# A change to a kernel

A Trainium2 kernel in raw Bass. Each change is traced through the code before it is run; then its result is given, and at the end why.

## The inputs

From the reference program:

~~~python
kernel_name = 'mk_perceiver_d1_seqx_r4_670a15'
~~~

The reference program's inputs, by name, type and shape:

~~~text
x: float32 [4, 256, 256]
ctx_1024: float32 [4, 4096, 256]
L0_xattn_w1_w: float32 [256, 256]
L0_xattn_w1_b: float32 [256]
L0_xattn_w2_w: float32 [256, 512]
L0_xattn_w2_b: float32 [256]
L0_attn_q_w: float32 [256, 256]
L0_attn_q_b: float32 [256]
L0_attn_k_w: float32 [256, 256]
L0_attn_k_b: float32 [256]
L0_attn_v_w: float32 [256, 256]
L0_attn_v_b: float32 [256]
L0_attn_o_w: float32 [256, 256]
L0_attn_o_b: float32 [256]
L0_ffn_gate_w: float32 [8, 256]
L0_ffn_wg: float32 [8, 1024, 256]
L0_ffn_wu: float32 [8, 1024, 256]
L0_ffn_wd: float32 [8, 256, 1024]
~~~

## The kernel

This version passes the check below. Parts that the changes do not touch are left out, as marked.

~~~python
import concourse.bass as bass
from concourse import mybir
from contextlib import ExitStack
# ... lines 4 to 9 stand in the diff
P = 128
BATCH, NTOK, D = 4, 256, 256
KEYS = 4096
TOK = BATCH * NTOK
TILES = TOK // P
TPB = NTOK // P
DUOS = TILES // 2
DC = D // P
KT = KEYS // P
BANK = 512
TPG = BANK // P
CHUNKS = KEYS // BANK
PIECES = KEYS // BANK
PAIR = 2
PAIRS = KT // PAIR
HEADS, DH, WIN = 16, 16, 64
HPC = P // DH
# ... lines 27 to 34 stand in the diff
NMAT = 3
MATGROUPS = MAT // BANK
SLOT_TILES = (TOK * TOPK + E * (P - 1)) // P
SLOTS = SLOT_TILES * P
ROW = D + 2
RESULTS = TOK * TOPK
WARM = 8
EPS = 1e-5
LOWEST = -3.0e38
MASKED = -1.0e30
FIRST = 1
# ... lines 46 to 49 left out
WAITING = BESIDE * CHUNKS // MATGROUPS
GPB_ACT = GPB - MATGROUPS
def perceiver(nc, x, ctx, w1_w, w1_b, w2_w, w2_b, q_w, q_b, k_w, k_b, v_w, v_b, o_w, o_b,
              gate_w, wg, wu, wd, out):
    stack = ExitStack()
    with stack:
        def sb(name, cols, dt=F32):
            return stack.enter_context(nc.sbuf_tensor(name, [P, cols], dt))
        def sem(name):
            return stack.enter_context(nc.semaphore(name))
# ... lines 60 to 62 left out
        region_a = sb("region_a", 2 * KT * D)
        region_s = sb("region_s", TPB * KEYS)
        region_w = sb("region_w", 4 * MAT)
        def cut(region, widths):
            at, parts = 0, []
            for w in widths:
                parts.append(region[:, at:at + w])
                at += w
            assert at <= region.shape[1], (at, region.shape)
            return parts
        ctx_sb = [region_a[:, n * KT * D:(n + 1) * KT * D].rearrange("p (t d) -> p t d", t=KT) for n in range(2)]
        scores = [region_s[:, n * KEYS:(n + 1) * KEYS] for n in range(TPB)]
        w_nat0, w_nat1, w_turn0, w_turn1 = cut(region_w, [MAT] * 4)
        w_nat, w_turn = [w_nat0, w_nat1], [w_turn0, w_turn1]
        xn_f, xnT_f, w1T_f, w1_nat, w2_nat, q_nat, k_nat, v_nat, o_nat = cut(
            region_s, [TILES * D, DC * TOK, DC * D, DC * D, DC * 2 * D, DC * D, DC * D, DC * D, DC * D])
# ... lines 79 to 95 stand in the diff
        rows = [r.rearrange("p (t d) -> p t d", t=TILES) for r in (rows0, rows1)]
        x3n = rows[0][:, :, 0:D]
        x3nT = x3nT_f.rearrange("p (c n) -> p c n", c=DC)
        hid = [x3nT_f[:, n * INNER:(n + 1) * INNER] for n in range(2)]
        xg0, xg1, hidT0, hidT1, yt0, yt1, silu0, silu1 = cut(region_w, [ROW] * 2 + [INNER] * 2 + [D] * 2 + [INNER] * 2)
        xg, hidT, yt, silu = [xg0, xg1], [hidT0, hidT1], [yt0, yt1], [silu0, silu1]
        y_f = region_a[:, 0:2 * TILES * D]
# ... lines 103 to 105 left out
        bfT_t = sb("bfT", DC * TOK)
        bfT = bfT_t[:, :].rearrange("p (c n) -> p c n", c=DC)
        def two_parts(name, cols):
            return [stack.enter_context(nc.sbuf_tensor(f"{name}_{part}", [P, cols], F32R)) for part in ("high", "low")]
# ... lines 110 to 113 left out
        bf_hi, bf_lo = [t[:, 2 * DC * BANK:].rearrange("p (n c k) -> p n c k", n=2, c=DC) for t in wide_parts]
# ... lines 115 to 120 left out
        vwT = sb("vwT", DC * D)[:, :].rearrange("p (c n) -> p c n", c=DC)
        owT = sb("owT", DC * D)[:, :].rearrange("p (c n) -> p c n", c=DC)
        gwT = sb("gwT", DC * E)[:, :].rearrange("p (c e) -> p c e", c=DC)
        ident = sb("ident", P)
# ... lines 125 to 131 stand in the diff
        qbc = sb("qb_cols", DC)
        kbc = sb("kb_cols", DC)
        b2r = sb("b2_rows", D)
        vbr = sb("vb_rows", D)
# ... lines 136 to 141 left out
        cmax = sb("chunk_max", TPB * CHUNKS)[:, :].rearrange("p (t c) -> p t c", t=TPB)
        nmax = sb("neg_max", TPB)
        lpart = sb("piece_sums", TPB * PIECES)[:, :].rearrange("p (t c) -> p t c", t=TPB)
# ... lines 145 to 153 stand in the diff
        ties = ties_f.rearrange("p (t e f) -> p t e f", t=TILES, e=E)
        lower_i = sb("lower_i", E * E)[:, :].rearrange("p (e f) -> p e f", e=E)
        place = sb("place", TILES * E)[:, :].rearrange("p (t e) -> p t e", t=TILES)
# ... lines 157 to 169 left out
        before = sb("chosen_before", TILES * E)[:, :].rearrange("p (t e) -> p t e", t=TILES)
# ... lines 171 to 174 left out
        first = sb("first_tile", E)
# ... lines 176 to 179 left out
        psum = stack.enter_context(nc.psum_tensor("psum", [P, 8 * BANK], F32))
        bank = [psum[:, n * BANK:(n + 1) * BANK] for n in range(8)]
# ... lines 182 to 187 left out
        ctx_loaded = [[sem(f"ctx_loaded{n}_{q}") for q in range(4)] for n in range(2)]
        w_loaded = [sem(f"w_loaded{n}") for n in range(2)]
        w_stored = [sem(f"w_stored{n}") for n in range(2)]
# ... lines 191 to 197 left out
        scores_done, scores_out = sem("scores_done"), sem("scores_out")
        max_ready, exp_done = sem("max_ready"), sem("exp_done")
        probs_turned, probsT_high, probsT_ready = sem("probs_turned"), sem("probsT_high"), sem("probsT_ready")
        pv_done = sem("pv_done")
        w_turned, w_out, waiting_out = sem("w_turned"), sem("w_out"), sem("waiting_out")
        oT_ready = sem("oT_ready")
# ... lines 204 to 212 stand in the diff
        p3_done, p3_act = sem("p3_done"), sem("p3_act")
        lm_ready, gate_exp = sem("lm_ready"), sem("gate_exp_done")
        chosen_ready, counts_done, ranks_done = sem("chosen_ready"), sem("counts_done"), sem("ranks_done")
# ... lines 216 to 226 left out
        hid_turned, hidT_ready = sem("hid_turned"), sem("hidT_ready")
        y_done, y_ready = sem("y_done"), sem("y_ready")
        y_stored = [sem(f"y_stored{n}") for n in range(2)]
# ... lines 230 to 237 stand in the diff
                 (k_nat.rearrange("p (c n) -> p c n", c=DC), k_w.rearrange("(c p) n -> p c n", p=P)),
                 (v_nat.rearrange("p (c n) -> p c n", c=DC), v_w.rearrange("(c p) n -> p c n", p=P)),
                 (o_nat.rearrange("p (c n) -> p c n", c=DC), o_w.rearrange("(c p) n -> p c n", p=P))]
        biases = [(vbr[:, :], v_b.rearrange("(a n) -> a n", a=1).broadcast_to([P, D])),
                  (obr[:, :], o_b.rearrange("(a n) -> a n", a=1).broadcast_to([P, D]))]
        for c in range(DC):
            biases.append((gwT[:, c, :], gate_w[:, c * P:(c + 1) * P].rearrange("e p -> p e")))
        biases += [(cols[:, :], b.rearrange("(c p) -> p c", p=P)) for cols, b in ((qbc, q_b), (kbc, k_b))]
# ... lines 246 to 248 left out
        def _(sp):
# ... lines 250 to 253 left out
            with nc.allow_non_contiguous_dma(reason="a small column, once"):
                for (dst, src), loaded in zip(small, [w1_loaded, b1_loaded, w2_loaded, b2_loaded] + [small_loaded] * (len(small) - 4)):
                    sp.dma_start(dst, src).then_inc(loaded, 16)
            def load_ctx(b, n, quarters):
                src = ctx[bass.ds(b, 1)].rearrange("a (p t) d -> p (a t) d", p=P)
                for q in quarters:
                    t = slice(q * KT // 4, (q + 1) * KT // 4)
                    sp.dma_start(ctx_sb[n][:, t, :], src[:, t, :]).then_inc(ctx_loaded[n][q], 16)
            def load_piece(b, k):
                e = b * EPB + k // NMAT
                m = k % NMAT
                if m < 2:
                    src = (wg, wu)[m][bass.ds(e, 1)].rearrange("a (c p) n -> p (a c) n", p=P)
                    dst = w_nat[k % 2].rearrange("p (c n) -> p c n", c=IC)
                else:
                    src = wd[bass.ds(e, 1)].rearrange("a (c p) n -> p (a c) n", p=P)
                    dst = w_nat[k % 2].rearrange("p (c n) -> p c n", c=DC)
                sp.dma_start(dst, src).then_inc(w_loaded[k % 2], 16)
            def store_piece(b, k):
# ... lines 273 to 276 left out
                else:
                    sp.wait_ge(w_out, b * GPB_ACT + (k + 1 - (k > WAITING)) * MATGROUPS + FIRST)
                sp.dma_start(wt_dram[bass.ds(e, 1), :, m * MAT:(m + 1) * MAT].rearrange("a p n -> p (a n)"),
                             w_turn[k % 2]).then_inc(w_stored[k % 2], 16)
# ... lines 281 to 356 left out
        def _(pool):
            for room in rooms:
                pool.sem_inc(room, FIRST)
            nc.gpsimd.memset(zeros, 0.0).then_inc(consts, 1)
# ... lines 361 to 364 left out
            nc.gpsimd.memset(ident[:, :], 0.0).then_inc(pool_step, 1)
            nc.gpsimd.memset(mask[0][:, :], 0.0).then_inc(pool_step, 1)
            nc.gpsimd.memset(mask[1][:, :], 0.0).then_inc(pool_step, 1)
            nc.gpsimd.memset(head_rows[:, :], 1.0).then_inc(pool_step, 1)
# ... lines 369 to 380 left out
            for t in range(TPB):
                nc.gpsimd.affine_select(out=mask[t][:, :], in_=mask[t][:, :], compare_op=ALU.is_ge, fill=MASKED, base=t * P - KEY0[t],
                                        pattern=[[-1, SEEN[t]]], channel_multiplier=1).then_inc(pool_step, 1)
            nc.gpsimd.affine_select(out=head_rows[:, :], in_=head_rows[:, :], compare_op=ALU.is_ge, fill=0.0, base=0,
                                    pattern=[[-DH, HPC]], channel_multiplier=1).then_inc(pool_step, 1)
            pool.wait_ge(pool_step, 8)
            for t in range(TPB):
                nc.gpsimd.affine_select(out=mask[t][:, :], in_=mask[t][:, :], compare_op=ALU.is_ge, fill=MASKED, base=WIN - t * P + KEY0[t],
                                        pattern=[[1, SEEN[t]]], channel_multiplier=-1).then_inc(consts, 1)
# ... lines 390 to 395 stand in the diff
                    b = i * 2 + n
                    if n == 0:
                        pool.wait_ge(scores_done, i * (2 * TPB * CHUNKS) + FIRST)
                        for m in range(2):
                            nc.gpsimd.tensor_copy(bf_hi[:, m], bfT[:, :, bass.ds(i * (2 * NTOK) + m * NTOK, NTOK)]).then_inc(queries_high, 1)
                    for g in range(0, PAIRS, 2):
                        if g == 0:
                            pool.wait_ge(scores_done, b * (TPB * CHUNKS) + TPB * CHUNKS + FIRST)
                            for q in range(4):
                                pool.wait_ge(ctx_loaded[n][q], i * 16 + 16)
                        elif g >= 4:
                            pool.wait_ge(pv_done, b * PAIRS + g - 3 + FIRST)
                        if g == 0 or g >= 4:
                            nc.gpsimd.tensor_tensor(pool_pause[:, g:g + 1], zeros[:, 0:1], zeros[:, 0:1], ALU.add)
                        nc.gpsimd.tensor_copy(val_hi[:, g % 4], ctx_sb[n][:, g * PAIR:(g + 1) * PAIR, :]).then_inc(val_high[0], 1)
            pool.wait_ge(pv_done, BATCH * PAIRS + FIRST)
# ... lines 412 to 451 stand in the diff
            pool.wait_ge(rows_ready, TOPK + 2)
            pool.wait_ge(probs_written, TOPK)
            pool.wait_ge(zero_stored, 16)
            for n in range(TOPK):
                pool.wait_ge(slots_ready, n + 1)
                for t in range(TILES):
                    pool.indirect_dma_start(
                        out=xg_dram, out_offset=bass.IndirectOffsetOnAxis(ap=slot[n][:, t:t + 1], axis=0),
                        in_=rows[n][:, t, :], in_offset=None).then_inc(scattered[n], 16)
            def store_results(j, n, before):
# ... lines 462 to 466 left out
                nc.gpsimd.tensor_tensor(pool_pause[:, 0:1], zeros[:, 0:1], zeros[:, 0:1], ALU.add).then_inc(paused, 1)
# ... lines 468 to 477 left out
        def _(act):
            def deviation(k, s):
                two = slice(2 * s, 2 * s + 2)
                act.wait_ge(var_ready, k * DUOS + s + 1)
                nc.scalar.activation(sd[:, two], mv[:, two, 1], ACT.Sqrt, bias=eps_c[:, :]).then_inc(sd_ready, 1)
            def turned_norm(k, dst, banks, done, at, out):
                deviation(k, 0)
                for s in range(DUOS):
                    if s + 1 < DUOS:
                        deviation(k, s + 1)
                    act.wait_ge(done, at + s)
                    copy(dst[:, :, 2 * s * P:(2 * s + 2) * P], bank[banks[s]].rearrange("p (c n) -> p c n", c=DC)).then_inc(out, 1)
            def copy(dst, src):
                return nc.scalar.activation(dst, src, ACT.Copy)
# ... lines 492 to 500 left out
            for s in range(4):
                act.wait_ge(setup_done, 8 + s)
                kc, half = s // 2, s % 2
                nc.scalar.activation(bfT[:, kc, half * BANK:(half + 1) * BANK], bank[(2, 7, 0, 1)[s]], ACT.Identity,
                                     bias=b1c[:, kc:kc + 1], scale=float(D) ** -0.5).then_inc(setup_act, 1)
# ... lines 506 to 509 left out
            with act.Fori(0, BATCH // 2) as i:
                for n in range(2):
                    b = i * 2 + n
                    def expert_out(g):
                        k = g // MATGROUPS
                        if g % MATGROUPS == 0:
                            act.wait_ge(w_stored[k % 2], b * (16 * PPB // 2) + 16 * (k // 2) + FIRST)
                        act.wait_ge(w_turned, b * GPB + g + 1 + FIRST)
                        copy(w_turn[k % 2][:, (g % MATGROUPS) * BANK:(g % MATGROUPS + 1) * BANK], bank[4 + g % 2]).then_inc(w_out, 1)
                    def ctx_out(ch):
                        for c in range(DC):
                            act.wait_ge(ctx_turned, b * (CHUNKS * DC) + (ch * DC + c + 1))
                            if c == 0 and ch < 2:
                                act.wait_ge(pv_done, b * PAIRS + FIRST)
                            elif c == 0:
                                act.wait_ge(scores_done, b * (CHUNKS * TPB) + (ch - 1) * TPB + FIRST)
                            copy(ctxT_hi[:, ch % 2, c, :], bank[c]).then_inc(ctxT_high, 1)
                    def probs(k):
                        for t in range(TPB):
                            part = scores[t][:, k * (KEYS // PIECES):(k + 1) * (KEYS // PIECES)]
                            nc.scalar.activation(part, part, ACT.Exp, bias=nmax[:, t:t + 1],
                                                 accum_out=lpart[:, t, k:k + 1]).then_inc(exp_done, 1)
                    def values_high(g):
                        if g >= 4:
                            act.wait_ge(pv_done, b * PAIRS + g - 3 + FIRST)
                        copy(val_hi[:, g % 4], ctx_sb[n][:, g * PAIR:(g + 1) * PAIR, :]).then_inc(val_high[1], 1)
# ... lines 536 to 541 left out
                    act.wait_ge(max_ready, b * TPB + TPB)
                    act.wait_ge(x1_ready, b + FIRST)
                    probs(0)
                    values_high(1)
                    for g in range(PAIRS):
                        act.wait_ge(probs_turned, b * PAIRS + g + 1 + FIRST)
                        act.wait_ge(pv_done, b * PAIRS + max(g - 1, 0) + FIRST)
                        copy(pT_hi[:, g % 2], bank[g % 2].rearrange("p (k n) -> p k n", k=PAIR)).then_inc(probsT_high, 1)
                        if g % 2 == 0 and g // 2 + 1 < PIECES:
                            probs(g // 2 + 1)
                        elif g % 2 == 1 and g + 2 < PAIRS:
                            values_high(g + 2)
                    for g in range(BESIDE * CHUNKS + MATGROUPS, GPB):
# ... lines 555 to 582 stand in the diff
                copy(rows[1][:, t, 0:D], x3n[:, t, :]).then_inc(rows_ready, 1)
            act.wait_ge(lm_ready, 1)
            nc.scalar.activation(ex, ex, ACT.Exp).then_inc(gate_exp, 1)
            nc.scalar.activation(act_pause[:, :], zeros[:, 0:1], ACT.Silu)
            def group_of(n, g):
                return w_up[n].rearrange("p (m c n) -> p m c n", m=2, c=DC)[:, g // 2, :, g % 2 * BANK:(g % 2 + 1) * BANK]
            def high(n, g):
                copy(w_hi[:, g % 3], group_of(n, g)).then_inc(high_ready, 1)
            def tile_step(j, n, first=False, last=False):
# ... lines 592 to 595 left out
                nc.scalar.activation(silu[n][:, 0:BANK], bank[0], ACT.Silu).then_inc(silu_ready, 1)
                act.wait_ge(g_done, j * 2 + 2)
                nc.scalar.activation(silu[n][:, BANK:INNER], bank[1], ACT.Silu).then_inc(silu_ready, 1)
# ... lines 599 to 605 left out
            def tile_hidT(j, n):
                for half in range(2):
                    act.wait_ge(hid_turned, j * 2 + half + 1)
                    copy(hidT[n][:, half * BANK:(half + 1) * BANK], bank[4 + half]).then_inc(hidT_ready, 1)
# ... lines 610 to 620 left out
        def _(dve):
            step = [0]
            def then(ins):
                step[0] += 1
                ins.then_inc(dve_step, 1)
                dve.wait_ge(dve_step, step[0])
# ... lines 627 to 649 left out
            for s in range(4):
                dve.wait_ge(setup_done, 12 + s)
                part = xr[:, 2 * s:2 * s + 2, :]
# ... lines 653 to 659 left out
            with dve.Fori(0, BATCH // 2) as i:
                for n in range(2):
# ... lines 662 to 677 left out
                    for ch in range(CHUNKS):
                        if ch + 1 < CHUNKS:
                            ctx_low(ch + 1)
                        for t in range(TPB):
                            dve.wait_ge(scores_done, b * (CHUNKS * TPB) + (ch * TPB + t + 1) + FIRST)
                            nc.vector.tensor_scalar(scores[t][:, ch * BANK:(ch + 1) * BANK], bank[2 + t], 1.0, LOWEST, ALU.mult, ALU.max,
                                                    accum_out=cmax[:, t, ch:ch + 1]).then_inc(scores_out, 1)
# ... lines 685 to 687 left out
                    def waiting_piece(g):
                        if g == 0:
                            dve.wait_ge(w_stored[WAITING % 2], b * (16 * PPB // 2) + 16 * (WAITING // 2) + FIRST)
                        at = WAITING * MATGROUPS + g
                        dve.wait_ge(w_turned, b * GPB + at + 1 + FIRST)
                        nc.vector.tensor_copy(w_turn[WAITING % 2][:, g * BANK:(g + 1) * BANK], bank[4 + at % 2]).then_inc(waiting_out, 1)
                    def values_low(g):
                        dve.wait_ge(val_high[g % 2], b * (PAIRS // 2) + g // 2 + 1)
                        nc.vector.tensor_tensor(val_lo[:, g % 4], ctx_sb[n][:, g * PAIR:(g + 1) * PAIR, :], val_hi[:, g % 4].bitcast(F32),
                                                ALU.subtract).then_inc(val_ready, 1)
                    def probs_low(g):
                        dve.wait_ge(probsT_high, b * PAIRS + g + 1)
                        nc.vector.tensor_tensor(pT_lo[:, g % 2], bank[g % 2].rearrange("p (k n) -> p k n", k=PAIR), pT_hi[:, g % 2].bitcast(F32),
                                                ALU.subtract).then_inc(probsT_ready, 1)
# ... lines 702 to 712 left out
                    dve.wait_ge(exp_done, b * (TPB * PIECES) + TPB * PIECES)
                    then_b(nc.vector.tensor_reduce(lsum[:, :], lpart, axis=X_AXIS, op=ALU.add), 1)
                    then_b(nc.vector.reciprocal(linv[:, :], lsum[:, :]), 2)
                    dve.wait_ge(pv_done, b * PAIRS + PAIRS + FIRST)
# ... lines 717 to 720 left out
                    for t in range(TPB):
                        part = xr[:, bass.ds(b * TPB + t, 1), :].rearrange("p a d -> p (a d)")
                        last = nc.vector.scalar_tensor_tensor(out=part, in0=bank[6][:, t * D:(t + 1) * D], scalar=linv[:, t:t + 1], in1=part,
                                                              op0=ALU.mult, op1=ALU.add)
                    last.then_inc(x1_ready, 1)
            step[0] += BATCH * PER
            dve.wait_ge(x1_ready, BATCH + FIRST)
            dve.wait_ge(probs_turned, BATCH * PAIRS + FIRST)
            layer_norm(1, x2n, lambda s: None)
# ... lines 730 to 791 stand in the diff
                then(nc.vector.tensor_tensor(part, part, bank[s].rearrange("p (t d) -> p t d", t=2), ALU.add))
            layer_norm(2, x3n, output)
            dve.wait_ge(p3_done, 5)
            then(nc.vector.tensor_copy(lo, bank[4][:, 0:TILES * E].rearrange("p (t e) -> p t e", t=TILES)))
            def over_e(col):
                return col.rearrange("p (t a) -> p t a", a=1).broadcast_to([P, TILES, E])
            then(nc.vector.tensor_reduce(lmax[:, :], lo, axis=X_AXIS, op=ALU.max))
            nc.vector.tensor_tensor(ex, lo, over_e(lmax[:, :]), ALU.subtract).then_inc(lm_ready, 1)
            other = lo.rearrange("p t (a f) -> p t a f", a=1).broadcast_to([P, TILES, E, E])
            own = lo.rearrange("p t (e a) -> p t e a", a=1).broadcast_to([P, TILES, E, E])
            nc.vector.tensor_tensor(above, other, own, ALU.is_gt)
# ... lines 803 to 808 left out
            nc.vector.tensor_scalar(chosen, place, float(TOPK) - 0.5, None, ALU.is_lt).then_inc(chosen_ready, 1)
# ... lines 810 to 814 left out
            nc.vector.tensor_reduce(csum[:, :], chosen.rearrange("p t e -> p e t"), axis=X_AXIS, op=ALU.add).then_inc(sums_ready, 1)
# ... lines 816 to 825 left out
            for n in range(TOPK):
                nc.vector.tensor_tensor(rows[n][:, :, D], psel[n][:, :], ginv[:, :], ALU.mult).then_inc(probs_written, 1)
# ... lines 828 to 856 left out
            def tile_hid(j, n):
                for half in range(2):
                    dve.wait_ge(silu_ready, j * 2 + half + 1)
                    dve.wait_ge(u_done, j * 2 + half + 1)
                    cols = slice(half * BANK, (half + 1) * BANK)
# ... lines 862 to 899 left out
        def _(pe):
# ... lines 901 to 924 left out
            for s in range(4):
                kc, half = s // 2, s % 2
# ... lines 927 to 944 left out
            with pe.Fori(0, BATCH // 2) as i:
                for n in range(2):
# ... lines 947 to 969 left out
                    def turn_expert(g):
# ... lines 971 to 977 left out
                        for q in range(TPG):
                            if k % NMAT < 2:
                                src = w_nat[k % 2].rearrange("p (c n) -> p c n", c=IC)[:, TPG * (gq % 2) + q, (gq // 2) * P:(gq // 2 + 1) * P]
                            else:
                                ic = 2 * gq + q // 2
                                src = w_nat[k % 2].rearrange("p (c n) -> p c n", c=DC)[:, q % 2, ic * P:(ic + 1) * P]
# ... lines 984 to 994 left out
                    def turn_probs(g):
# ... lines 996 to 1001 left out
                        for k in range(PAIR):
                            for t in range(TPB):
                                at = k * NTOK + t * P
                                last = turn(bank[g % 2][:, at:at + P], scores[t][:, (g * PAIR + k) * P:(g * PAIR + k + 1) * P])
                        last.then_inc(probs_turned, 1)
                    def weigh(g):
                        pe.wait_ge(val_ready, b * PAIRS + g + 1)
                        pe.wait_ge(probsT_ready, b * PAIRS + g + 1 + FIRST)
                        if g == 0:
                            pe.wait_ge(x1_ready, b + FIRST)
# ... lines 1012 to 1017 left out
                        last.then_inc(pv_done, 1)
# ... lines 1019 to 1031 left out
            pe.wait_ge(x1_ready, BATCH + FIRST)
            pe.wait_ge(w_out, BATCH * GPB_ACT + FIRST)
            def project(s):
                half, w, hc = s // (2 * DC), (qwT, kwT)[s // DC % 2], s % DC
                if s >= 4:
                    pe.wait_ge(p2_act, s - 3)
                for c in range(DC):
                    last = nc.tensor.matmul(bank[(4 + s) % 8], w[:, c, hc * P:(hc + 1) * P], x2nT[:, c, half * BANK:(half + 1) * BANK],
                                            start=c == 0, stop=c == DC - 1)
                last.then_inc(proj_done, 1)
            for s in range(DUOS):
                turn_two(1, s, x2n, bank[s]).then_inc(p2_done, 1)
                if s >= 1:
                    pe.wait_ge(p2_act, 2)
                    project(s - 1)
            pe.wait_ge(p2_act, 4)
# ... lines 1048 to 1109 stand in the diff
                        last = nc.tensor.matmul(bank[s][:, t * D:(t + 1) * D], headsT[:, c, (2 * s + t) * P:(2 * s + t + 1) * P],
                                                owT[:, c, :], start=c == 0, stop=c == DC - 1)
                last.then_inc(p2c_done, 1)
# ... lines 1113 to 1138 left out
            def turn_hid(j, n):
# ... lines 1140 to 1142 left out
                for half in range(2):
                    for k in range(TPG):
                        at = (half * TPG + k) * P
                        last = turn(bank[4 + half][:, k * P:(k + 1) * P], hid[n][:, at:at + P])
                    last.then_inc(hid_turned, 1)
            def tile_up(j, n):
                for g in range(2 * DC):
# ... lines 1150 to 1156 left out
                    for c in range(DC):
                        cols = slice(c * P, (c + 1) * P)
# ... lines 1159 to 1165 left out
            def tile_down(j, n, arrived):
# ... lines 1167 to 1169 left out
                for ic in range(IC):
                    if ic % TPG == 0:
                        pe.wait_ge(hidT_ready, j * 2 + ic // TPG + 1)
                    at = ic * D
# ... lines 1174 to 1212 left out
~~~

## The check

Each version is built for the chip and then run in the instruction-level simulator with its race detector on. The run must end, and the outputs must be finite and agree with the reference within bounds. A version can fail by a data race, a semaphore race, a deadlock, NaN or inf, wrong values, a read of memory that it has not written, or a refusal by the build. The simulator fills memory that was never written with NaN and refuses most reads of bytes that still belong to an earlier tile.

## Change 1, to the kernel above

~~~diff
--- before.py
+++ after.py
@@ -4,6 +4,7 @@
 F32 = mybir.dt.float32
 F32R = mybir.dt.float32r
 I32 = mybir.dt.int32
+BF16 = mybir.dt.bfloat16
 ALU = mybir.AluOpType
 ACT = mybir.ActivationFunctionType
 X_AXIS = mybir.AxisListType.X
@@ -27,8 +28,13 @@
 SEEN = [P, P + WIN]
 KEY0 = [0, P - WIN]
 UNITS = [(t, hc) for t in range(2) for hc in range(DC)]
-GROUPS = [HPC * (t + 1) // 4 for t, _ in UNITS]
-GROUP0 = [sum(GROUPS[:u]) for u in range(len(UNITS))]
+QUAD = 32
+QUADS = P // QUAD
+SIDES = 2
+GROUPS = [SIDES * (t + 1) for t, _ in UNITS]
+WORK = [(b, u) for b in range(BATCH) for u in range(len(UNITS))]
+LOOK = 3
+GROUP0 = [sum(GROUPS[v] for _, v in WORK[:n]) for n in range(len(WORK) + 1)]
 E, INNER, TOPK = 8, 1024, 2
 IC = INNER // P
 MAT = D * INNER // P
@@ -79,17 +85,16 @@
         xn = xn_f.rearrange("p (t d) -> p t d", t=TILES)
         xnT = xnT_f.rearrange("p (c n) -> p c n", c=DC)
         w1T = w1T_f.rearrange("p (c n) -> p c n", c=DC)
-        qT_f, kT_f, v_f, x2nT_f, sl0, sl1, sl2, sl3 = cut(region_a, [DC * TOK] * 4 + [HPC * P] * 2 + [HPC * NTOK] * 2)
-        qT, kT, x2nT = [r.rearrange("p (c n) -> p c n", c=DC) for r in (qT_f, kT_f, x2nT_f)]
-        v_tok = v_f.rearrange("p (t d) -> p t d", t=TILES)
+        qT_f, k_side_f, x2nT_f, sl0, sl1, sl2, sl3 = cut(region_a, [DC * TOK, SIDES * DC * TOK, DC * TOK] + [HPC * P] * 2 + [HPC * NTOK] * 2)
+        qT, x2nT = [r.rearrange("p (c n) -> p c n", c=DC) for r in (qT_f, x2nT_f)]
+        k_side = k_side_f.rearrange("p (a c n) -> p a c n", a=SIDES, c=DC)
         local = [s.rearrange("p (h k) -> p h k", h=HPC) for s in (sl0, sl1, sl2, sl3)]
         x2n_f, pT_f, _, headsT_f = cut(region_s, [TILES * D, 4 * BANK, DC * TOK, DC * TOK])
         pT = pT_f.rearrange("p (r k n) -> p r k n", r=4, k=TPG)
         x2n = x2n_f.rearrange("p (t d) -> p t d", t=TILES)
-        q_own0, q_own1, v_own_f = cut(region_w, [HPC * P, HPC * P, TPB * DC * HPC * (P + DH)])
+        v_wide_f, = cut(region_w, [TILES * HEADS * QUAD])
+        v_wide = v_wide_f.rearrange("p (t h n) -> p t h n", t=TILES, h=HEADS)
         headsT = headsT_f.rearrange("p (c n) -> p c n", c=DC)
-        q_own = [s.rearrange("p (h n) -> p h n", h=HPC) for s in (q_own0, q_own1)]
-        v_own = v_own_f.rearrange("p (t c n) -> p t c n", t=TPB, c=DC)
         w_up = [region_a[:, n * 2 * MAT:(n + 1) * 2 * MAT] for n in range(2)]
         w_down = [region_a[:, (4 + n) * MAT:(5 + n) * MAT] for n in range(2)]
         rows0, rows1, x3nT_f = cut(region_s, [TILES * ROW] * 2 + [DC * TOK])
@@ -125,7 +130,10 @@
         no_row = sb("no_row", ROW)
         zeros = no_row[:, 0:D + 1]
         mask = [sb(f"mask{t}", SEEN[t]) for t in range(TPB)]
+        ident_b = sb("ident_bf16", P, BF16)
+        mask_b = [sb(f"mask{t}_bf16", SIDES * SEEN[t], BF16) for t in range(TPB)]
         head_rows = sb("head_rows", HPC)
+        side = sb("side_rows", SIDES)
         earlier = sb("earlier", P)
         ones = sb("ones", P)
         b1c = sb("b1_cols", DC)
@@ -145,9 +153,10 @@
         lsum = sb("sums", TPB)
         linv = sb("inv_sums", TPB)
         oT = sb("cross_outT", DC * NTOK)[:, :].rearrange("p (c n) -> p c n", c=DC)
-        hmax, hbias, hsum, hinv = [sb(name, len(UNITS) * HPC)[:, :].rearrange("p (u h) -> p u h", u=len(UNITS))
-                                   for name in ("head_max", "head_bias", "head_sum", "head_inv")]
-        pause, act_pause, pool_pause = sb("pause", 1), sb("act_pause", 1), sb("pool_pause", PAIRS)
+        hmax, hsum, hinv = [sb(name, len(UNITS) * HPC)[:, :].rearrange("p (u h) -> p u h", u=len(UNITS))
+                            for name in ("head_max", "head_sum", "head_inv")]
+        pause, kb_even = sb("pause", 1), sb("kb_even", DC)
+        act_pause, pool_pause = sb("act_pause", 1), sb("pool_pause", PAIRS)
         lo = sb("logits", TILES * E)[:, :].rearrange("p (t e) -> p t e", t=TILES)
         above_f, ties_f, cmp23_f = cut(region_w[:, 4 * MAT - 2048:4 * MAT], [TILES * E * E] * 2 + [SLOT_TILES * (E - 1)])
         above = above_f.rearrange("p (t e f) -> p t e f", t=TILES, e=E)
@@ -204,9 +213,9 @@
         fused_done, x1_ready = sem("fused_done"), sem("x1_ready")
         p2_done, proj_done, p2_act, p2_dve = sem("p2_done"), sem("proj_done"), sem("p2_act"), sem("p2_dve")
         zeroed = sem("zeroed")
-        q_ready, v_ready = sem("q_ready"), sem("v_ready")
-        local_done, row_max, bias_ready, local_exp = sem("local_done"), sem("row_max"), sem("bias_ready"), sem("local_exp")
-        inv_ready, normed = sem("inv_ready"), sem("normed")
+        masks_ready, sides_ready, k_odd = sem("masks_ready"), sem("sides_ready"), sem("k_odd")
+        local_done, row_max, less_max, local_exp = sem("local_done"), sem("row_max"), sem("less_max"), sem("local_exp")
+        row_sum, inv_ready, normed = sem("row_sum"), sem("inv_ready"), sem("normed")
         local_turned, localT_ready, localpv_done = sem("local_turned"), sem("localT_ready"), sem("localpv_done")
         heads_ready = sem("heads_ready")
         p2c_done = sem("p2c_done")
@@ -230,8 +239,18 @@
         y_loaded = [sem(f"y_loaded{n}") for n in range(TILES)]
         paused = sem("paused")
         out_ready, out_stored = sem("out_ready"), sem("out_stored")
-        rooms = [w_turned, pv_done, scores_done, local_done, localpv_done, probs_turned, *w_stored, local_turned,
-                 probsT_ready, scores_out, w_out, x1_ready, row_max, localT_ready, heads_ready]
+        rooms = [w_turned, pv_done, scores_done, probs_turned, *w_stored, probsT_ready, scores_out, w_out, x1_ready]
+        def seen_scores(u):
+            t = UNITS[u][0]
+            return psum[:, 0:QUADS * BANK].rearrange("p (j n) -> p j n", j=QUADS)[:, :, 0:SIDES * SEEN[t]].rearrange(
+                "p j (a k) -> p j a k", a=SIDES)
+        def seen_local(u):
+            t = UNITS[u][0]
+            return local[u][:, :, KEY0[t]:KEY0[t] + SEEN[t]]
+        def by_quad(part):
+            return part.rearrange("p (j a) k -> p j a k", a=SIDES)
+        def over_keys(cols, u):
+            return cols.rearrange("p (h a) -> p h a", a=1).broadcast_to([P, HPC, SEEN[UNITS[u][0]]])
         small = [(w1_nat.rearrange("p (c n) -> p c n", c=DC), w1_w.rearrange("(c p) n -> p c n", p=P)),
                  (w2_nat.rearrange("p (c n) -> p c n", c=DC), w2_w.rearrange("(c p) n -> p c n", p=P)),
                  (q_nat.rearrange("p (c n) -> p c n", c=DC), q_w.rearrange("(c p) n -> p c n", p=P)),
@@ -390,6 +409,10 @@
             nc.gpsimd.affine_select(out=head_rows[:, :], in_=head_rows[:, :], compare_op=ALU.is_ge, fill=0.0, base=DH - 1,
                                     pattern=[[DH, HPC]], channel_multiplier=-1).then_inc(consts, 1)
             pool.wait_ge(consts, N_CONST)
+            nc.gpsimd.tensor_copy(ident_b[:, :], ident[:, :]).then_inc(masks_ready, 1)
+            for t in range(TPB):
+                nc.gpsimd.tensor_copy(mask_b[t][:, :].rearrange("p (a k) -> p a k", a=SIDES),
+                                      mask[t][:, :].rearrange("p (a k) -> p a k", a=1).broadcast_to([P, SIDES, SEEN[t]])).then_inc(masks_ready, 1)
             pool.wait_ge(setup_act, 11)
             with pool.Fori(0, BATCH // 2) as i:
                 for n in range(2):
@@ -412,40 +435,15 @@
             pool.wait_ge(w_turned, BATCH * GPB + FIRST)
             for n in range(2):
                 pool.wait_ge(w_stored[n], 16 * E * NMAT // 2 + FIRST)
-            nc.gpsimd.memset(v_own_f, 0.0).then_inc(zeroed, 1)
+            nc.gpsimd.memset(v_wide_f, 0.0).then_inc(zeroed, 1)
             for hc in range(DC):
                 nc.gpsimd.memset(local[DC + hc][:, :, 0:KEY0[1]], 0.0).then_inc(zeroed, 1)
             pool.dma_start(xg_dram.rearrange("(t p) d -> p t d", p=P),
                            no_row[:, :].rearrange("p (a d) -> p a d", a=1).broadcast_to([P, SLOT_TILES, ROW])).then_inc(zero_stored, 16)
-            pool.wait_ge(p2_act, 4 + DC)
-            def local_queries(b, u):
-                t, hc = UNITS[u]
-                src = qT[:, hc, bass.ds(b * NTOK + t * P, P)].rearrange("p (a n) -> p a n", a=1).broadcast_to([P, HPC, P])
-                own = head_rows[:, :].rearrange("p (h a) -> p h a", a=1).broadcast_to([P, HPC, P])
-                nc.gpsimd.tensor_tensor(q_own[u % 2], src, own, ALU.mult).then_inc(q_ready, 1)
-            def local_norm(b, u):
-                t = UNITS[u][0]
-                pool.wait_ge(inv_ready, b * len(UNITS) + u + 1)
-                part = local[u][:, :, KEY0[t]:KEY0[t] + SEEN[t]]
-                nc.gpsimd.tensor_tensor(part, part, hinv[:, u, :].rearrange("p (h a) -> p h a", a=1).broadcast_to([P, HPC, SEEN[t]]),
-                                        ALU.mult).then_inc(normed, 1)
-            def local_batch(b, more):
-                for u in range(len(UNITS)):
-                    if u < 3 or more:
-                        local_norm(b if u < 3 else b + 1, (u + 1) % 4)
-                    if u < 1 or more:
-                        pool.wait_ge(local_done, b * len(UNITS) + u + 2 + FIRST)
-                        local_queries(b if u < 1 else b + 1, (u + 3) % 4)
-            local_queries(0, 0)
-            local_queries(0, 1)
-            local_norm(0, 0)
-            pool.wait_ge(local_done, 1 + FIRST)
-            local_queries(0, 2)
-            pool.wait_ge(p2_act, 4 + 3 * DC)
-            with pool.Fori(0, BATCH - 1) as b:
-                local_batch(b, True)
-            local_batch(BATCH - 1, False)
-            pool.wait_ge(localpv_done, BATCH * len(UNITS) + FIRST)
+            for n, (b, u) in enumerate(WORK):
+                pool.wait_ge(inv_ready, n + 1)
+                nc.gpsimd.tensor_tensor(seen_local(u), seen_local(u), over_keys(hinv[:, u, :], u), ALU.mult).then_inc(normed, 1)
+            pool.wait_ge(localpv_done, len(WORK))
             for n in range(TOPK):
                 nc.gpsimd.iota(rows[n][:, :, D + 1], pattern=[[P * TOPK, TILES]], base=n, channel_multiplier=TOPK,
                                allow_small_or_imprecise_dtypes=True).then_inc(rows_ready, 1)
@@ -555,28 +553,38 @@
                         expert_out(g)
             turned_norm(1, x2nT, range(DUOS), p2_done, 1, p2_act)
             act.wait_ge(biases_loaded, 16 * len(biases))
+            act.wait_ge(sides_ready, 1 + DC)
             for s in range(4 * DC):
                 act.wait_ge(proj_done, s + 1)
-                half, (dst, bias), c = s // (2 * DC), ((qT, qbc), (kT, kbc))[s // DC % 2], s % DC
-                nc.scalar.activation(dst[:, c, half * BANK:(half + 1) * BANK], bank[(4 + s) % 8], ACT.Identity,
-                                     bias=bias[:, c:c + 1]).then_inc(p2_act, 1)
-            def local_softmax(b, u):
-                t = UNITS[u][0]
-                act.wait_ge(bias_ready, b * len(UNITS) + u + 1)
-                for h in range(HPC):
-                    part = local[u][:, h, KEY0[t]:KEY0[t] + SEEN[t]]
-                    last = nc.scalar.activation(part, part, ACT.Exp, bias=hbias[:, u, h:h + 1], scale=float(DH) ** -0.5,
-                                                accum_out=hsum[:, u, h:h + 1])
-                last.then_inc(local_exp, 1)
-            def local_batch(b, more):
-                for u in range(len(UNITS)):
-                    if u < 2 or more:
-                        local_softmax(b if u < 2 else b + 1, (u + 2) % 4)
-            local_softmax(0, 0)
-            local_softmax(0, 1)
-            with act.Fori(0, BATCH - 1) as b:
-                local_batch(b, True)
-            local_batch(BATCH - 1, False)
+                half, c = s // (2 * DC), s % DC
+                cols = slice(half * BANK, (half + 1) * BANK)
+                if s // DC % 2 == 0:
+                    nc.scalar.activation(qT[:, c, cols], bank[(4 + s) % 8], ACT.Identity, bias=qbc[:, c:c + 1]).then_inc(p2_act, 1)
+                else:
+                    nc.scalar.activation(k_side[:, 0, c, cols], bank[(4 + s) % 8], ACT.Identity, bias=kb_even[:, c:c + 1],
+                                         scale=side[:, 0:1]).then_inc(p2_act, 1)
+            def local_softmax(n):
+                b, u = WORK[n]
+                act.wait_ge(less_max, n + 1)
+                nc.scalar.activation(seen_local(u), seen_local(u), ACT.Exp, scale=float(DH) ** -0.5).then_inc(local_exp, 1)
+            def local_evict(n):
+                b, u = WORK[n]
+                for g in range(GROUPS[u]):
+                    at = GROUP0[n] + g
+                    act.wait_ge(local_turned, at + 1)
+                    copy(pT[:, at % 4], bank[4 + at % 2].rearrange("p (k n) -> p k n", k=TPG)).then_inc(localT_ready, 1)
+            def local_out(n):
+                b, u = WORK[n]
+                t, hc = UNITS[u]
+                act.wait_ge(localpv_done, n + 1)
+                copy(headsT[:, hc, b * NTOK + t * P:b * NTOK + (t + 1) * P], bank[6 + n % 2][:, 0:P]).then_inc(heads_ready, 1)
+            for n in range(LOOK):
+                local_softmax(n)
+            for n in range(len(WORK)):
+                local_evict(n)
+                local_out(n)
+                if n + LOOK < len(WORK):
+                    local_softmax(n + LOOK)
             turned_norm(2, x3nT, range(DUOS), p3_done, 1, p3_act)
             for half in range(2):
                 t = slice(half * TPG, (half + 1) * TPG)
@@ -730,62 +738,54 @@
             dve.wait_ge(xn_ready, 2 * TILES)
             dve.wait_ge(biases_loaded, 16 * len(biases))
             then(nc.vector.tensor_tensor(xr, xr, obr[:, :].rearrange("p (a d) -> p a d", a=1).broadcast_to([P, TILES, D]), ALU.add))
-            def local_values(b):
-                dve.wait_ge(localpv_done, b * len(UNITS) + FIRST)
-                for t in range(TPB):
-                    dst = v_own[:, t].rearrange("p c (h n) -> p (c h) n", h=HPC)[:, :, 0:DH]
-                    last = nc.vector.tensor_copy(dst, v_tok[:, bass.ds(b * TPB + t, 1), :].rearrange("p a (h n) -> p (a h) n", n=DH))
-                last.then_inc(v_ready, 1)
-            def local_max(b, u):
-                t = UNITS[u][0]
-                dve.wait_ge(local_done, b * len(UNITS) + u + 1 + FIRST)
-                wide = P if t == 0 else NTOK
-                nc.vector.memset(pause[:, 0:1], 0.0)
-                for h in range(HPC):
-                    at = (u * HPC * P if t == 0 else 0) + h * wide
-                    last = nc.vector.tensor_tensor_reduce(
-                        out=local[u][:, h, KEY0[t]:KEY0[t] + SEEN[t]], in0=psum[:, at:at + SEEN[t]], in1=mask[t][:, :],
-                        scale=1.0, scalar=LOWEST, op0=ALU.add, op1=ALU.max, accum_out=hmax[:, u, h:h + 1])
-                last.then_inc(row_max, 1)
-                dve.wait_ge(row_max, b * len(UNITS) + u + 1 + FIRST)
-                nc.vector.tensor_scalar(hbias[:, u, :], hmax[:, u, :], -float(DH) ** -0.5, None, ALU.mult).then_inc(bias_ready, 1)
-            def local_inv(b, u):
-                dve.wait_ge(local_exp, b * len(UNITS) + u + 1)
+            then(nc.vector.tensor_reduce(side[:, :], head_rows[:, :].rearrange("p (j a) -> p a j", a=SIDES), axis=X_AXIS, op=ALU.add))
+            nc.vector.tensor_copy(pause[:, :], zeros[:, 0:1]).then_inc(sides_ready, 1)
+            for c in range(DC):
+                nc.vector.tensor_tensor(kb_even[:, c:c + 1], kbc[:, c:c + 1], side[:, 0:1], ALU.mult).then_inc(sides_ready, 1)
+            def odd_keys(s):
+                half, c = s // (2 * DC), s % DC
+                dve.wait_ge(proj_done, s + 1)
+                nc.vector.tensor_scalar(k_side[:, 1, c, half * BANK:(half + 1) * BANK], bank[(4 + s) % 8], kbc[:, c:c + 1], side[:, 1:2],
+                                        ALU.add, ALU.mult).then_inc(k_odd, 1)
+            for s in (2, 3, 6, 7):
+                odd_keys(s)
+            def local_max(n):
+                b, u = WORK[n]
+                dve.wait_ge(local_done, n + 1)
+                nc.vector.tensor_reduce(hmax[:, u, :], seen_scores(u), axis=X_AXIS, op=ALU.max).then_inc(row_max, 1)
+                if n >= len(UNITS):
+                    dve.wait_ge(local_turned, GROUP0[n - len(UNITS) + 1])
+                dve.wait_ge(row_max, n + 1)
+                nc.vector.tensor_tensor(by_quad(seen_local(u)), seen_scores(u), by_quad(over_keys(hmax[:, u, :], u)),
+                                        ALU.subtract).then_inc(less_max, 1)
+            def local_sum(n):
+                b, u = WORK[n]
+                dve.wait_ge(local_exp, n + 1)
+                nc.vector.tensor_reduce(hsum[:, u, :], seen_local(u), axis=X_AXIS, op=ALU.add).then_inc(row_sum, 1)
+                dve.wait_ge(row_sum, n + 1)
                 nc.vector.reciprocal(hinv[:, u, :], hsum[:, u, :]).then_inc(inv_ready, 1)
-            def local_evict(b, u, groups):
-                for g in groups:
-                    at = GROUP0[u] + g
-                    dve.wait_ge(local_turned, b * sum(GROUPS) + at + 1 + FIRST)
-                    nc.vector.tensor_copy(pT[:, at % 4], bank[4 + at % 2].rearrange("p (k n) -> p k n", k=TPG)).then_inc(localT_ready, 1)
-            def local_out(b, u):
-                t, hc = UNITS[u]
-                dve.wait_ge(localpv_done, b * len(UNITS) + u + 1 + FIRST)
-                nc.vector.tensor_copy(headsT[:, hc, bass.ds(b * NTOK + t * P, P)], bank[6 + u % 2][:, 0:P]).then_inc(heads_ready, 1)
-            def local_batch(b, more):
-                for u in range(len(UNITS)):
-                    local_evict(b, u, range(2))
-                    if u < 3 or more:
-                        local_inv(b if u < 3 else b + 1, (u + 1) % 4)
-                    if u < 2 or more:
-                        local_max(b if u < 2 else b + 1, (u + 2) % 4)
-                    local_evict(b, u, range(2, GROUPS[u]))
-                    local_out(b, u)
-                if more:
-                    local_values(b + 1)
-            local_max(0, 0)
-            local_max(0, 1)
-            local_inv(0, 0)
-            for s in range(4):
+            def values(s):
                 dve.wait_ge(proj_done, 4 * DC + s + 1)
-                nc.vector.tensor_tensor(v_tok[:, 2 * s:2 * s + 2, :], bank[(4 + 4 * DC + s) % 8].rearrange("p (t d) -> p t d", t=2),
-                                        vbr[:, :].rearrange("p (a d) -> p a d", a=1).broadcast_to([P, 2, D]),
-                                        ALU.add).then_inc(p2_dve, 1)
-            dve.wait_ge(p2_dve, 4)
+                src = bank[(4 + 4 * DC + s) % 8].rearrange("p (t h d) -> p t h d", t=2, d=DH)
+                add = vbr[:, :].rearrange("p (a h d) -> p a h d", a=1, d=DH).broadcast_to([P, 2, HEADS, DH])
+                for a in range(SIDES):
+                    last = nc.vector.tensor_tensor(v_wide[:, 2 * s:2 * s + 2, a::SIDES, a * DH:(a + 1) * DH],
+                                                   src[:, :, a::SIDES, :], add[:, :, a::SIDES, :], ALU.add)
+                last.then_inc(p2_dve, 1)
             dve.wait_ge(zeroed, 1 + DC)
-            local_values(0)
-            with dve.Fori(0, BATCH - 1) as b:
-                local_batch(b, True)
-            local_batch(BATCH - 1, False)
+            local_max(0)
+            values(0)
+            values(1)
+            local_max(1)
+            local_sum(0)
+            values(2)
+            values(3)
+            local_max(2)
+            for n in range(len(WORK)):
+                if n + 1 < len(WORK):
+                    local_sum(n + 1)
+                if n + LOOK < len(WORK):
+                    local_max(n + LOOK)
             def output(s):
                 dve.wait_ge(p2c_done, s + 1)
                 part = xr[:, 2 * s:2 * s + 2, :]
@@ -1048,62 +1048,74 @@
             for s in range(DUOS - 1, 4 * DC):
                 project(s)
             pe.wait_ge(p2_act, 4 + 4 * DC)
-            def local_score(b, u):
+            def local_score(n):
+                b, u = WORK[n]
                 t, hc = UNITS[u]
-                pe.wait_ge(q_ready, b * len(UNITS) + u + 1)
-                pe.wait_ge(row_max, b * len(UNITS) + (0 if u == 1 else u) + FIRST)
-                for h in range(HPC):
-                    at = u * HPC * P + h * P if t == 0 else h * NTOK
-                    last = nc.tensor.matmul(psum[:, at:at + SEEN[t]], q_own[u % 2][:, h, :],
-                                            kT[:, hc, bass.ds(b * NTOK + KEY0[t], SEEN[t])], start=True, stop=True)
+                if n > 0:
+                    pe.wait_ge(less_max, n)
+                wide = SIDES * SEEN[t]
+                for j in range(QUADS):
+                    nc.tensor.matmul(bank[j][:, 0:wide], ident_b[:, :], mask_b[t][:, :], start=True, stop=False)
+                first = b * NTOK + KEY0[t]
+                for j in range(QUADS):
+                    quad = slice(j * QUAD, (j + 1) * QUAD)
+                    last = nc.tensor.matmul(bank[j][:, 0:wide], qT[quad, hc, b * NTOK + t * P:b * NTOK + (t + 1) * P],
+                                            k_side[quad, :, hc, first:first + SEEN[t]], start=False, stop=True)
                 last.then_inc(local_done, 1)
-            def local_turn(b, u, g):
-                tiles = UNITS[u][0] + 1
-                at = GROUP0[u] + g
-                pe.wait_ge(localT_ready, b * sum(GROUPS) + max(at - 1, 0) + FIRST)
-                for k in range(TPG):
-                    h, kt = (g * TPG + k) // tiles, k % tiles
+            def blocks(u, g):
+                kt, a = g // SIDES, g % SIDES
+                return [(k, SIDES * k + a, kt) for k in range(TPG)]
+            def local_turn(n, g):
+                b, u = WORK[n]
+                at = GROUP0[n] + g
+                if at > 1:
+                    pe.wait_ge(localT_ready, at - 1)
+                for k, h, kt in blocks(u, g):
                     last = turn(bank[4 + at % 2][:, k * P:(k + 1) * P], local[u][:, h, kt * P:(kt + 1) * P])
                 last.then_inc(local_turned, 1)
-            def local_weigh(b, u):
+            def local_weigh(n):
+                b, u = WORK[n]
                 t, hc = UNITS[u]
-                tiles = t + 1
-                if u == 0:
-                    pe.wait_ge(v_ready, b + 1)
-                pe.wait_ge(heads_ready, b * len(UNITS) + max(u - 1, 0) + FIRST)
+                if n > 1:
+                    pe.wait_ge(heads_ready, n - 1)
                 for g in range(GROUPS[u]):
-                    pe.wait_ge(localT_ready, b * sum(GROUPS) + GROUP0[u] + g + 1 + FIRST)
-                    for k in range(TPG):
-                        h, kt = (g * TPG + k) // tiles, k % tiles
-                        last = nc.tensor.matmul(bank[6 + u % 2][:, 0:P], v_own[:, kt, hc, h * P:(h + 1) * P], pT[:, (GROUP0[u] + g) % 4, k, :],
-                                                start=g == 0 and k == 0, stop=g == GROUPS[u] - 1 and k == TPG - 1)
+                    at = GROUP0[n] + g
+                    pe.wait_ge(localT_ready, at + 1)
+                    for k, h, kt in blocks(u, g):
+                        last = nc.tensor.matmul(bank[6 + n % 2][k * QUAD:(k + 1) * QUAD, 0:P], v_wide[:, b * TPB + kt, hc * HPC + h, :],
+                                                pT[:, at % 4, k, :], start=g == 0, stop=g == GROUPS[u] - 1)
                     if g + 2 < GROUPS[u]:
-                        local_turn(b, u, g + 2)
+                        local_turn(n, g + 2)
                 last.then_inc(localpv_done, 1)
-            def local_batch(b, more):
-                for u in range(len(UNITS)):
-                    pe.wait_ge(normed, b * len(UNITS) + u + 1)
-                    local_turn(b, u, 0)
-                    local_turn(b, u, 1)
-                    if u < 2 or more:
-                        local_score(b if u < 2 else b + 1, (u + 2) % 4)
-                    local_weigh(b, u)
-            local_score(0, 0)
-            local_score(0, 1)
-            for s in range(4):
+            def value_rows(s):
                 at = 4 + 4 * DC + s
                 pe.wait_ge(p2_act, at - 7)
+                if s >= 2:
+                    pe.wait_ge(k_odd, s - 1)
                 for t in range(2):
                     for c in range(DC):
                         last = nc.tensor.matmul(bank[at % 8][:, t * D:(t + 1) * D], x2nT[:, c, (2 * s + t) * P:(2 * s + t + 1) * P],
                                                 vwT[:, c, :], start=c == 0, stop=c == DC - 1)
                 last.then_inc(proj_done, 1)
+            pe.wait_ge(k_odd, 4)
+            pe.wait_ge(masks_ready, 1 + TPB)
+            local_score(0)
+            value_rows(0)
+            value_rows(1)
+            local_score(1)
+            value_rows(2)
+            value_rows(3)
+            local_score(2)
             pe.wait_ge(p2_dve, 4)
             pe.wait_ge(zeroed, 1 + DC)
-            with pe.Fori(0, BATCH - 1) as b:
-                local_batch(b, True)
-            local_batch(BATCH - 1, False)
-            pe.wait_ge(heads_ready, BATCH * len(UNITS) + FIRST)
+            for n in range(len(WORK)):
+                pe.wait_ge(normed, n + 1)
+                local_turn(n, 0)
+                local_turn(n, 1)
+                if n + LOOK < len(WORK):
+                    local_score(n + LOOK)
+                local_weigh(n)
+            pe.wait_ge(heads_ready, len(WORK))
             for s in range(4):
                 for t in range(2):
                     for c in range(DC):
~~~

### Trace

1. Hunks in order.
   - Constants: BF16, QUAD=32, SIDES=2, GROUPS [2,2,4,4], WORK of 16 items, LOOK=3, and GROUP0 over WORK.
   - Views: `k_side` in region_a, `v_wide` in region_w, and the small bf16 tiles `ident_b` and `mask_b`, plus `side` and `kb_even`.
   - Semaphores: masks_ready, sides_ready, k_odd, less_max and row_sum arrive. Several local ones leave `rooms`.
   - Pool: bf16 copies, the memset of `v_wide`, an unrolled norm loop.
   - ACT: q and even-key evictions, exp, transposes out of banks 4/5, heads out of banks 6/7.
   - DVE: side columns, odd keys, max/subtract on banks 0-3, sums, values.
   - PE: mask matmuls plus row-tile scores, column-tile weighing, value rows.

2. Do the views fit? region_a has 2·32·256 = 16384 columns. The cut takes 2048+4096+2048+2·1024+2·2048 = 14336. `x2nT` starts at 6144, as before. `v_wide` is 8·16·32 = 4096 of 8192 columns, clear of `above` at 6144. The bf16 tiles add 256+512+768 = 1536 bytes per partition; growth is small and the total cannot be formed.

3. Are the side columns right? `head_rows` is 1 for rows 16h..16h+15. "p (j a) -> p a j" sums heads 2j+a, so side a marks rows of parity a. The reduce goes through `then`, which waits on dve_step. Two `kb_even` writes and the pause copy bring sides_ready to 3, and ACT waits for `1 + DC` = 3. Even keys are psum·side0 + kb·side0; odd keys are (psum+kb)·side1. Both formulas hold.

4. Scores. `ident_b`/`mask_b` start banks 0..3 over all 128 partitions and 256 or 384 columns. The fp32 row-tile matmul j then adds to bank j with start=False. Does another row tile share a bank? No: j chooses the bank. The mask is 0 or about -1e30 in bf16, finite. PE waits masks_ready 3 = 1 + 2 and k_odd 4. Its p2_act wait, 4+8 = 12, covers the even keys and qT.

5. Scores reuse. Item 1 waits less_max 1, after the subtract of item 0; item 15 waits 15. DVE waits local_done n+1. The reduce and subtract are separated by row_max n+1. Local tile reuse: n=4 waits local_turned GROUP0[1]=2; n=7 waits GROUP0[4]=12; n=15 waits GROUP0[12]=36. That covers every transpose of item n-4, and `normed` behind it. `hinv` reuse is covered by the same chain through local_exp.

6. Layout of weighing. Group g has kt=g//2, a=g%2, block k, head 2k+a. Output rows are 32k..32k+31. `v_wide` fills columns 16a..16a+15 for parity a, so the other head adds zeros. start at g=0 clears each quadrant separately, as the Trainium skill's PSUM page gives for `first_mm`. Four column tiles share bank 6 or 7 on disjoint quadrants. For t=1 the first 64 key columns are zeroed, and PE waits zeroed 3.

7. Rings. turn(at) waits localT_ready at-1, so bank 4+at%2 was evicted from group at-2. pT slot at%4: the turn of group at is issued after the weigh of at-2 or later, and PE matmuls complete in program order, so ACT's wait on local_turned covers at-4. Banks 6/7: item n waits heads_ready n-1, the eviction of n-2. `rows` writing on Pool waits localpv_done 16. These all close.

8. Can it stall? DVE: max0, values 0 and 1, max1, sum0, values 2 and 3, max2, then sum(n+1), max(n+3). ACT: three exps, then evict, out, exp(n+3). At n=0 PE needs normed 1, from inv_ready 1; score(3) needs less_max 3 from max2; weigh(0) needs evict(0), which follows exp(2). At n=8 score(11) needs max(10), reached in DVE's turn n=7 after sum(8). At n=12 the last exp, 15, follows out(12). The last turn only evicts. No cycle. The semaphores removed from `rooms` also lost FIRST in every printed wait, so the counts agree.

9. Values. vr0..3 use banks 12+s mod 8 = 4,5,6,7. They wait p2_act 5..8 and k_odd has already reached 4. DVE waits proj_done 9..12, and p2_dve reaches 4 before PE weighs. The memset precedes through zeroed 3. This closes.

10. Projection banks. Project s goes to bank (4+s)%8; keys are s=2,3,6,7, so banks 6,7,2,3. ACT: `act.wait_ge(proj_done, s + 1)`, then reads the whole bank into `k_side[:, 0, ...]`. DVE in `odd_keys`: `dve.wait_ge(proj_done, s + 1)`, then reads the same bank into `k_side[:, 1, ...]`. Is there any wait between the two? p2_act is awaited only by PE here; k_odd likewise. sides_ready 3 orders only DVE's setup before ACT's first projection. For s=2 both wait proj_done 3; ACT has s=0 and 1 to do first, DVE none. For s=3, 6 and 7 the streams can meet again, over 128 partitions and 512 columns.

11. Does read against read matter? The bytes are unchanged by both, so an ordinary data hazard does not arise. But the Trainium skill's PSUM page states that two engines on the same bank and quadrant at once raise a collision, ScalarE read with VectorE read included, and that the readers can get wrong data. Elsewhere the printed code orders the pair: `probs_low` waits `probsT_high` before reading the bank ACT has just read. The key eviction has no such wait.

12. Remaining operands. Matmul rhs `k_side[quad, :, hc, ...]` has two free dims of 2·SEEN against a flat output; the `hmax` output is flat 8 against 4×2. Element counts match; whether the builder wants equal shapes is not shown. Row starts 0/32/64/96 are legal, and Pool touches no PSUM.

13. Forecast. Values, counts and rings close. What stays open is the unordered ACT and DVE read of banks 6, 7, 2 and 3 during key eviction, a bank conflict on schedules where they overlap; it is uncertain only in whether the detector counts read against read. The shape question ranks below it. A bank conflict is the likelier first failure, by a small margin.

Verdict before the run: it fails with a data race (chance of passing: 47 in 100).

### Result

The version failed with a data race.

~~~text
PsumBankConflict: PSUM bank conflict (core 0): Activation READ(psum) and the earlier DVE READ(psum) both use PSUM bank 6, partitions 0-31, and nothing orders them: the earlier instruction is DVE instruction #378 and engine Activation is only synchronized with DVE instructions through #377.
Prior Instruction I-2300 : DVE TensorScalarPtr wait:S[proj_done]>=3 out=[dt.float32@region_a_set+4096:[[16384, 128], [1, 512]]] in=[dt.float32@psum_set+3072:[[4096, 128], [1, 512]], dt.float32@kb_cols_set:[[2, 128], [1, 1]], dt.float32@side_rows_set+1:[[2, 128], [1, 1]]] op0=AluOpType.add reverse0=False op1=AluOpType.mult reverse1=False apply_transpose=False is_tensor_scalar_addr=False is_scalar_tensor_tensor=False is_tensor_tensor_scan=False negate_second_output=False  update:S[k_odd]++1
Current Instruction I-1372 : ACT Activation wait:S[proj_done]>=3 out=[dt.float32@region_a_set+2048:[[16384, 128], [1, 512]]] in=[dt.float32@psum_set+3072:[[4096, 128], [1, 512]], dt.float32@kb_even_set:[[2, 128], [1, 1]], dt.float32@side_rows_set:[[2, 128], [1, 1]], 0] func=ActivationFunctionType.Identity  update:S[p2_act]++1
~~~

## Trying a fix

Steps 10 and 11 found it: I-2300 is `odd_keys(2)` on DVE, I-1372 ACT's even-key eviction, both released by proj_done 3 on bank 6. The same pair meets on banks 7, 2 and 3. ACT must wait for the matching k_odd count, 1 to 4.

~~~diff
--- before.py
+++ after.py
@@ -562,4 +562,5 @@
                     nc.scalar.activation(qT[:, c, cols], bank[(4 + s) % 8], ACT.Identity, bias=qbc[:, c:c + 1]).then_inc(p2_act, 1)
                 else:
+                    act.wait_ge(k_odd, half * DC + c + 1)
                     nc.scalar.activation(k_side[:, 0, c, cols], bank[(4 + s) % 8], ACT.Identity, bias=kb_even[:, c:c + 1],
                                          scale=side[:, 0:1]).then_inc(p2_act, 1)
~~~

For s = 2, 3, 6, 7 the new wait asks for k_odd 1, 2, 3, 4, the order in which DVE raises it. DVE's four reads need only proj_done, and PE's projections need p2_act no higher than 4, so no cycle forms. No count or space changes. Later uses of these banks already wait for both readers. What remains is a fault in the local attention that the early stop hid. Chance of passing: 77 in 100.

The patched version passed the check.

The run confirms that the wait orders the two readers of banks 6, 7, 2 and 3; the hidden fault that the forecast feared did not show. It was not run on a chip. The patch cures the fault and keeps all of the change. It fixes one order, DVE first; a wait that let ACT read first would also keep the two apart. PE's later `pe.wait_ge(k_odd, 4)` is now also implied by its wait for `p2_act`.

## Why change 1 failed

The deciding rule is that no two engines may use one PSUM bank and quadrant together, reads included. It comes from the message and from the Trainium skill's PSUM page. Before the change only ACT read the key projections out of these banks, so no second reader had to be ordered. That page reports an error status and wrong data for readers that overlap, so on a chip the run could end with that error and with wrong keys wherever the two reads overlap (not run).

The trace in hindsight. The forecast before the first run was right. Step 10 decided it by setting both `proj_done` waits beside each other and finding nothing between them; step 11 supplied the read-against-read rule. One phrase is false, in step 8: "The last turn only evicts". In turn n=15 ACT runs `local_evict(n)` and also `local_out(n)`; only the softmax is skipped, as it is from n=13 on. The no-cycle finding stands. Step 13's doubt whether the detector counts two reads is settled by the message: it does. Step 12's doubt about operand shapes is settled by the patched version, which builds and passes with the same operands.

To carry over. When a change lets a second engine use a PSUM bank and quadrant, even only to read it, check that some chain of waits puts one access after the other's completion; waiting on the same producer semaphore does not order the two.
